# A change to a kernel

A Trainium2 kernel in raw Bass. Each change is traced through the code before it is run; then its result is given, and at the end why.

## The inputs

From the reference program:

~~~python
kernel_name = 'mk_conv_attn_hybrid_d4_conv_nhwc128_r4_fb3479'
~~~

The reference program's inputs, by name, type and shape:

~~~text
x: float32 [4, 16, 16, 32]
L0_conv_w_qkv: float32 [32, 96]
L0_conv_b_qkv: float32 [96]
L0_conv_w_dw: float32 [96, 1, 3, 3]
L0_conv_b_dw: float32 [96]
L0_conv_pconv_off_w: float32 [4, 8, 8, 3, 3]
L0_conv_w_off: float32 [4, 18, 32]
L0_conv_b_off: float32 [4, 18]
L0_conv_pconv_mask_w: float32 [8, 8, 3, 3]
L0_conv_w_mask: float32 [9, 32]
L0_conv_b_mask: float32 [9]
L0_conv_w_proj: float32 [32, 32]
L0_conv_b_proj: float32 [32]
L1_conv_reduction_kernel: float32 [32, 4]
L1_conv_attention_kernel: float32 [4, 4]
L1_conv_conv_kernels: float32 [4, 3, 3, 32, 32]
L1_conv_bias: float32 [4, 32]
L1_conv_bn_scale: float32 [32]
L1_conv_bn_bias: float32 [32]
L1_conv_bn_mean: float32 [32]
L1_conv_bn_var: float32 [32]
L2_attn_Wq: float32 [32, 32]
L2_attn_Wk: float32 [32, 32]
L2_attn_Wv: float32 [32, 32]
L2_ffn_router_w: float32 [32, 8]
L2_ffn_router_b: float32 [8]
L2_ffn_expert_w: float32 [8, 32, 32]
L2_ffn_expert_b: float32 [8, 32]
L3_attn_mask: bool [4, 1024]
L3_attn_wq_w: float32 [512, 32]
L3_attn_wq_b: float32 [512]
L3_attn_wk_w: float32 [512, 32]
L3_attn_wk_b: float32 [512]
L3_attn_wv_w: float32 [512, 32]
L3_attn_wv_b: float32 [512]
L3_attn_dense_w: float32 [32, 512]
L3_attn_dense_b: float32 [32]
L3_ffn_sigma: float32 [16]
L3_ffn_phi: float32 [1024, 16]
L3_ffn_M_u: float32 [4, 3, 32, 32]
L3_ffn_M_phi_plus: float32 [4, 16, 32, 32]
L3_ffn_M_phi_minus: float32 [4, 16, 32, 32]
L3_ffn_log_weights: float32 [4]
L3_ffn_gumbel: float32 [4]
~~~

## The kernel

This version passes the check below. Parts that the changes do not touch are left out, as marked.

~~~python
from contextlib import ExitStack
import concourse.bass as bass
from concourse import mybir
F32 = mybir.dt.float32
BF16 = mybir.dt.bfloat16
ALU = mybir.AluOpType
ACT = mybir.ActivationFunctionType
AX = mybir.AxisListType
P = 128
B, H, W, C = 4, 16, 16, 32
N = H * W
NH = N // P
T = B * NH
# ... lines 14 to 19 left out
HP, WP = H + 2, W + 2
E = 8
NHEAD, D = 16, 32
HG = NHEAD * D // P
# ... lines 24 to 26 left out
STU = 2 * NF * D + KU * D
DH = NHEAD * D
HCOLS = 2 * D + 2
ROUND = 1.5 * 2.0 ** 23
BANK = 512
CST = (("ident", P), ("bmask", B), ("base", NH * 2 * J), ("boff", NOFF), ("pidx", 2), ("cs", 2 * NH),
       ("tokidx", 2), ("lt4", 16), ("lt8", 64), ("neghalf", 8), ("quarter", NF), ("frac", NSC),
       ("fold", C), ("headsel", 64),
# ... lines 35 to 41 left out
L3 = (("dense", HG * D), ("denseb", D), ("wv", HG * P), ("bv", 3 * HG))
# ... lines 43 to 45 left out
TURN = (("cs_out", N), ("expand", NHEAD * D))
NPART = 3 * NHEAD
MQ, QK, LQ, SQ = (E * C + E) // 4, 2 * DH // 4, 3 * DH // 4, STU // 4
# ... lines 49 to 58 left out
        self.sem, self.names, self.said = semaphore, names.split(), 0
# ... lines 60 to 62 left out
    def step(self, name):
        assert self.names[self.said] == name, (self.names[self.said], name)
        self.said += 1
        return 1
def hybrid(nc, x_ch, cst_d, front_d, pw_d, l1_d, attk_d, l2_d, moe_d, moeb_d, l3w_d, l3b_d, l3_d, turn_d, sigma_d, stu_d, toep_d, parity_d, out, DBG=()):
    with ExitStack() as ctx:
# ... lines 69 to 109 left out
        kv = sb("kv", [P, 2 * (N + WP)])
# ... lines 111 to 155 left out
        ks_sb = sb("ks_sb", [P, HG * B * 2])
# ... lines 157 to 175 left out
        fk, vcs = arena[:, 0:4096], arena[:, 4096:4096 + T * HG * 4 * HCOLS]
# ... lines 177 to 197 left out
        ks_bd = late[:, 5128:5640]
        prob, prob_t = late[:, 6144:6144 + B * 3 * P], late[:, 7680:7680 + B * 3 * P]
        heads_of, cs_rows = [late[:, 4096 + h * DH:4096 + (h + 1) * DH] for h in range(NH)], late[:, 6144:6144 + N]
        den_cs, den, oc = late[:, 6912:6912 + N], late[:, 7168:7168 + P], late[:, 7936:7936 + 2 * N]
        head_sum = sb("head_sum", [P, 3 * NHEAD])
        fold2 = sb("fold2", [P, 2 * D])
# ... lines 204 to 216 left out
        ps = ctx.enter_context(nc.psum_tensor("ps", [P, 8, BANK], F32))
        d_x, d_cst, d_front, d_pw, d_l1, d_l2, d_moe, d_l3, d_stu, d_toep, d_parity, d_late, d_out = (
            sem("loaded_" + n) for n in ("x", "cst", "front", "pw", "l1", "l2", "moe", "l3", "stu", "toep", "parity", "late", "out"))
        v0 = Steps(sem("vector_front"), "spare neg1 pos1 ahead identb npidx base stats moments eps xg "
                   + "qdiag " + " ".join(f"q{t}" for t in range(TAPS)) + " qsum k0 s20 s21 s30 s31 "
                   + " ".join(f"k{t}" for t in range(1, TAPS)) + " ksum"
# ... lines 223 to 230 left out
                   "rstd50 rstd51")
        d_rows = sem("index_rows_stored")
        d_den = sem("loaded_denominators")
        d_moe_out, d_lin_out, d_stu_out = (sem(n + "_split_stored") for n in ("moe", "lin", "stu"))
        d_moe_in, d_lin_in, d_stu_in = (sem(n + "_split_loaded") for n in ("moe", "lin", "stu"))
        d_ix = tuple(sem(f"index_loaded_{i}") for i in range(3))
        s_bc = sem("index_spread")
        s_bce = sem("index_copied")
        s_oh = sem("onehot_ready")
        s_gp = sem("samples_in_psum")
        s_ge = sem("samples_copied")
        s_pv = sem("values_product")
        s_px = sem("attention_exp")
        s_oa = sem("onehot_distance")
        s_os = sem("onehot_by_scalar")
        def unit_steps(u):
            names = []
            if u >= 2:
                names += [f"logit{u - 2}", f"peak{u - 2}"]
            if u >= 1:
                names += [f"keys{u - 1}"]
            if u >= 2:
                names += [f"w4p{u - 2}", f"part{u - 2}"]
            if u >= 1:
                names += [f"dots{u - 1}"]
            if u >= 3:
                names += [f"mixed{u - 3}"]
            if u >= 1:
                names += [f"wdots{u - 1}"]
            return names
        L = T - 1
        v1 = Steps(sem("vector_units"), " ".join(n for u in range(T) for n in unit_steps(u))
                   + f" logit{L - 1} peak{L - 1} keys{L} dots{L} w4p{L - 1} wdots{L} logit{L} peak{L} values{L - 1} mixed{L - 2} mixed{L - 1} w4p{L} values{L} mixed{L} inv att")
        t1 = Steps(sem("tensor_corner_sums"), f"corners{L - 2}")
        t2 = Steps(sem("tensor_conv"), "attT proj poolred katt conv x2T")
        a2 = Steps(sem("scalar_conv"), "attT poolred kexp y1")
        v2 = Steps(sem("vector_conv"), "x1 stats moments eps xpad pool poolbd kmax kneg kinv katt mix0 mix1 mix2 mix3"
                   " mixbd0 mixbd1 mixbd2 bmix bsum binv bcent bshift x2 x2t")
        LN = "sum cen sq var eps ln "
        v3 = Steps(sem("vector_attn"), LN + "kc score0 " + " ".join(f"score{b + 1} first{b} second{b} neg{b}" for b in range(B - 1))
                   + f" first{B - 1} second{B - 1} neg{B - 1} sinv pt1 pt3 ctx x3")
        a3 = Steps(sem("scalar_attn"), "lnT qc vt " + " ".join(f"exp{b} exp{B + b}" for b in range(B)) + " pt0 pt2")
        t3 = Steps(sem("tensor_attn"), "lnT qc kc vt score0 score1 score2 score3 pt0 pt1 pt2 pt3 pv")
        v4 = Steps(sem("vector_moe"), "sum0 cen0 sq0 var0 eps0 sum1 cen1 sq1 var1 eps1 ln0 ph0 pr0 pl0 ln1 ph1 pr1 s2a pl1 s1b s2b "
                   + "rlog0 rdiff0 rgt0 rank0 rlog1 rdiff1 rgt1 rank1 rmax rsub chosen esel esum einv gated y0 ynorm0 x40 y1 ynorm1 x41")
# ... lines 276 to 288 stand in the diff
        vz = Steps(sem("vector_select"), "z zmax zneg zinv soft zgt zeq zeqlt zadd rank hard diff w lenp length win wrow wcol wpick nwpick")
        az = Steps(sem("scalar_select"), "exp")
        v6 = Steps(sem("vector_stu"), "sum0 cen0 sq0 var0 eps0 sum1 cen1 ln0 ph0 pr0 sq1 pl0 var1 eps1 ln1 ph1 pr1 pl1 s1b "
                   + " ".join(f"vm{t}" for t in range(T)) + " ar1 x5p1 x6a x6")
        a6 = Steps(sem("scalar_stu"), "pm0 pd0 s1a pm1 pd1 vp0 vp1 vp2 vp3 ar0 x5p0 vp4 vp5 vp6 vp7")
        t6 = Steps(sem("tensor_stu"), "st0 v0 v1 st1 " + " ".join(f"v{t}" for t in range(2, T)) + " out")
        block = ctx.enter_context(nc.Block())
        img = lambda ap: ap.rearrange("p (y x) -> p y x", y=H)
        qkvp = qkv_pad[:].rearrange("p (j y x) -> p j y x", j=3, y=HP)
        q_mid = q_flat[:, W + 1:W + 1 + N]
        q_st = q_stack.rearrange("p (s y x) -> p s y x", s=2, y=H)
        xp = x1_pad[:].rearrange("p (y x) -> p y x", y=HP)
        kvv = kv[:].rearrange("p (j n) -> p j n", j=2)
        tabv = table[:].rearrange("p (q r s n) -> p q r s n", q=2, r=3, s=B * G)
        ohv = onehot[:].rearrange("p (u q j n) -> p u q j n", u=2, q=2, j=J)
        ixb = [b.rearrange("p (j n) -> p j n", j=J) for b in (indexb[:, 0:J * P], indexb[:, J * P:], spare_index)]
        gv = gath.rearrange("p (r a s d) -> p r a s d", r=2, a=2, s=NH * J)
        tok = lambda ap: ap.rearrange("p (t c) -> p t c", t=T)
        tokhb = lambda ap: ap.rearrange("p (h b c) -> p h b c", b=B, h=NH)
        vcv = vcs.rearrange("p (t g r n) -> p t g r n", t=T, g=HG, r=4)
        fqv = fq.rearrange("p (g h b n) -> p g h b n", g=HG, h=NH, b=B)
        mcv = mcs.rearrange("p (g b s e) -> p g b s e", g=HG, b=B, s=2)
        NV = T // 2
        tce = lambda ap: ap.rearrange("p (t c e) -> p t c e", e=E, c=C)
        def half_of(ap, q):
            return ap.rearrange("p (q n) -> p q n", q=2)[:, q, :]
        def parts_of(q):
            return half_of(parts, q).rearrange("p (t r c) -> p t r c", r=4, c=C)
        def stacked_half(q):
            return ps[:, 6 + q, :].bitcast(BF16)[:, 0:BANK]
        tiles4 = lambda ap: ap.rearrange("p (t c) -> p t c", c=C)
        def small(q):
            return ps[:, 6 + q, 0:KU * BANK // 4], ps[:, 6 + q, KU * BANK // 4:]
        TILES = [(r * B + b, r, b) for q in range(2) for r in range(2) for b in (2 * q, 2 * q + 1)]
        arp = ar_v.rearrange("p (i r q n) -> p i r q n", i=KU, r=2, q=2)
        x5pv = x5p.rearrange("p (r q n) -> p r q n", r=2, q=2)
        EB = (3, 4, 6, 7, 5, 0)
        psb = [ps[:, i, :].bitcast(BF16) for i in range(2)]
        image_and_pair = lambda i: (i // 4 * 2 + i % 2, i // 2 % 2)
        AR_BANK = 4
        S_BANK, M_BANK = 6, 7
        lin_ps, moe_ps, stu_ps = ps[:, 2:4, 0:LQ], ps[:, M_BANK, 0:2 * MQ], ps[:, S_BANK, 0:SQ]
        dense_ps = ps[:, 0, :].rearrange("p (b n) -> p b n", b=2)[:, :, 0:P]
        corner_sums = ps[:, 4, 0:J * HC]
        lin3 = lin_parts[:].rearrange("p (t n) -> p t n", t=3)
# ... lines 334 to 339 left out
        def rep(ap, n):
            return ap.unsqueeze(len(ap.shape)).broadcast_to(list(ap.shape) + [n])
# ... lines 342 to 359 left out
        def keys_product(engine, u):
            q = q_tok[:, u * C:(u + 1) * C].rearrange("p (g d) -> p g d", g=G)
            return engine.tensor_tensor(
                out=prod_k.rearrange("p (g n d) -> p g n d", g=G, d=HC),
                in0=samples(u, 0).rearrange("p (g s) (n d) -> p g (s n) d", g=G, d=HC),
                in1=q.unsqueeze(2).broadcast_to([P, G, 4 * K2, HC]), op=ALU.mult)
        def values_product(engine, u, groups=range(G)):
            w = half_of(w4p[:], u % 2).rearrange("p (g s n) -> p g s n", g=G, s=K2)
            for g in groups:
                ins = engine.tensor_tensor(
                    out=prod_v[u % 2].rearrange("p (g d s n) -> p g d s n", g=G, d=HC, s=K2)[:, g],
                    in0=samples(u, 1).rearrange("p (g s) (d n) -> p g d s n", g=G, n=4)[:, g],
                    in1=w[:, g].unsqueeze(1).broadcast_to([P, HC, K2, 4]), op=ALU.mult)
# ... lines 373 to 381 left out
        def heads_products(hg):
            return ps[:, 4 + hg, 0:B * HCOLS].rearrange("p (b n) -> p b n", b=B)
        @block.sync
        def _(sp):
# ... lines 386 to 394 left out
            for j, rows in QUARTERS:
                at = slice(j * QK, (j + 1) * QK)
                sp.dma_start(lin_raw[rows, 0:QK], l3w_d[0:C, at]).then_inc(d_l3, 16)
                sp.dma_start(lin_raw[rows, LQ:LQ + QK], l3b_d[0:1, at].broadcast_to([C, QK])).then_inc(d_l3, 16)
# ... lines 399 to 406 left out
            for u in range(1, T):
                for part in range(PARTS):
# ... lines 409 to 411 left out
                    sp.dma_start(ixb[u % 3][:, js, :].rearrange("p j n -> p (j n)"),
                                 rows_d[u * J:(u + 1) * J, :][js].rearrange("j n -> (j n)").unsqueeze(0).broadcast_to([P, J // PARTS * P]))\
# ... lines 414 to 444 left out
            sp.dma_start(late[0:2 * D, 3072:3072 + N], turn_d[0:2 * D, 0:N]).then_inc(d_late, 16)
            sp.dma_start(late[2 * D:P, 3072:3072 + N], turn_d[0:2 * D, 0:N]).then_inc(d_late, 16)
# ... lines 447 to 458 left out
            for b in range(B):
                first, second = (slice((2 * b + s) * NHEAD, (2 * b + s + 1) * NHEAD) for s in range(2))
                sp.dma_start(cs_rows[first, :], turn_d[0:NHEAD, 0:N]).then_inc(d_den, 16)
                sp.dma_start(cs_rows[second, :], turn_d[D:D + NHEAD, 0:N]).then_inc(d_den, 16)
                sp.dma_start(heads_of[0][first.start:second.stop, :], turn_d[2 * NHEAD:4 * NHEAD, N:N + DH]).then_inc(d_den, 16)
                sp.dma_start(heads_of[1][first, :], turn_d[NPART:NPART + NHEAD, N:N + DH]).then_inc(d_den, 16)
                sp.dma_start(heads_of[1][second, :], turn_d[0:NHEAD, N:N + DH]).then_inc(d_den, 16)
            sp.wait_ge(t5.sem, t5["kv3"])
# ... lines 467 to 471 left out
        def _(pool_e):
# ... lines 473 to 475 left out
            nc.gpsimd.memset(kv[:], 0.0).then_inc(g0.sem, g0.step("kvpad"))
# ... lines 477 to 495 left out
            nc.gpsimd.tensor_copy(fold2[0:2 * D, 0:D], c["fold"][0:2 * D, :]).then_inc(g0.sem, g0.step("folda"))
            pool_e.wait_ge(g0.sem, g0["folda"])
            nc.gpsimd.tensor_copy(fold2[2 * D:P, D:2 * D], c["fold"][2 * D:P, :]).then_inc(g0.sem, g0.step("foldb"))
# ... lines 499 to 512 left out
            for name, v, before in (("rstd3", v4, (g0, "ones")), ("rstd4", v5, (g0, "gated")), ("rstd5", v6, (g0, "rstd41"))):
# ... lines 514 to 519 left out
                if v is v4:
                    pool_e.wait_ge(a4.sem, a4["experts"])
                    pool_e.wait_ge(v4.sem, v4["esel"])
                    nc.gpsimd.tensor_tensor(out=tce(gated[:, NV * E * C:]),
                                            in0=experts.rearrange("p (t e c) -> p t c e", e=E, c=C),
                                            in1=chosen[:].rearrange("p (t e) -> p t e", e=E)[:, NV:].unsqueeze(2)
                                            .broadcast_to([P, T - NV, C, E]), op=ALU.mult).then_inc(g0.sem, g0.step("gated"))
        @block.scalar
        def _(act):
# ... lines 529 to 540 left out
            for j, (name, src) in enumerate((("q", ps[:, 0, 0:N]), ("k", ps[:, 1, 0:N]), ("v", ps[:, 4, 0:N]))):
                act.wait_ge(t0.sem, t0[name])
                nc.scalar.activation(qkvp[:, j, 1:1 + H, 1:1 + W], img(src), ACT.Identity, bias=f["bqkv"][:, j:j + 1])\
# ... lines 544 to 582 left out
            nc.scalar.activation(kvv[:, 1, 0:N], ps[:, 5, 0:N], ACT.Identity, bias=f["bdw"][:, 2:3])\
# ... lines 584 to 601 left out
            def unit_exp(u):
                act.wait_ge(v1.sem, v1[f"peak{u}"])
                at = (u % NH * B + u // NH) * G
                for g in range(G):
                    ins = nc.scalar.activation(pexp[:, g * K2:(g + 1) * K2], logit[:, g * K2:(g + 1) * K2], ACT.Exp,
                                               scale=-1.0, bias=peak[:, g:g + 1], accum_out=psum_[:, at + g:at + g + 1])
# ... lines 608 to 611 left out
            nc.scalar.activation(hat1, away, ACT.Abs, bias=neg1[:]).then_inc(a0.sem, a0.step("hat1a"))
            act.wait_ge(a0.sem, a0["hat1a"])
            nc.scalar.activation(hats.rearrange("p (n z) -> p n z", z=2)[:, :, 1], hat1, ACT.Relu,
                                 bias=pos1[:], scale=-1.0).then_inc(a0.sem, a0.step("hat1"))
# ... lines 616 to 618 left out
            def weights_prepared(u):
                if u == 0:
                    act.wait_ge(d_l3, 9 * 16)
                    bias = lin_raw[:, LQ:LQ + QK]
                    nc.scalar.activation(bias, bias, ACT.Identity, bias=pos1[:]).then_inc(aw.sem, aw.step("bias"))
# ... lines 624 to 635 left out
            def distances(u):
# ... lines 637 to 639 left out
                nc.scalar.activation(ohv[:, u % 2, 1, J - OWN:, :], ixb[u % 3][:, J - OWN:, :], ACT.Abs, bias=npidx[:])\
                    .then_inc(s_oa, 1)
            def own_one_hots(u):
                act.wait_ge(s_oa, u)
                nc.scalar.activation(ohv[:, u % 2, 1, J - OWN:, :], ohv[:, u % 2, 1, J - OWN:, :], ACT.Relu,
                                     bias=pos1[:], scale=-1.0).then_inc(s_os, 1)
# ... lines 646 to 662 left out
            nc.scalar.activation(pool_red[:].rearrange("p (b c) -> p b c", b=B), rep(ps[0:4, 2, 0:B], C), ACT.Relu).then_inc(a2.sem, a2.step("poolred"))
            act.wait_ge(vz.sem, vz["zneg"])
            nc.scalar.activation(soft[:], zsel[:], ACT.Exp, bias=zmax[:], accum_out=zsum[:])\
                .then_inc(az.sem, az.step("exp"))
            act.wait_ge(v2.sem, v2["kneg"])
            nc.scalar.activation(kexp[:], ps[:, 3, 0:4], ACT.Exp, scale=1.0 / 30.0, bias=kmax[:], accum_out=ksum_[:])\
# ... lines 669 to 671 left out
            nc.scalar.activation(y1, ps[:, 4, 0:N], ACT.Relu, bias=bshift[:], scale=bn_inv[:])\
# ... lines 673 to 675 left out
            for k in range(NF // 2):
                ins = nc.scalar.activation(stu_raw[:, k * D:(k + 1) * D], stu_ps[:, k * D:(k + 1) * D], ACT.Copy,
                                           scale=sig4[:, k:k + 1])
            ins.then_inc(aw.sem, aw.step("scaled"))
            copy(stu_raw[:, NF // 2 * D:], stu_ps[:, NF // 2 * D:], aw, "taps")
# ... lines 681 to 689 left out
            sc = score.rearrange("p (b k) -> p b k", b=B)
            pr = prob.rearrange("p (b k) -> p b k", b=B)
            for b, h in ((b, h) for b in range(B) for h in range(NH)):
                t = h * B + b
                if h == 0:
                    act.wait_ge(v3.sem, v3[f"neg{b}"])
                keys = slice(0, P) if h == 0 else slice(P, 3 * P)
                nc.scalar.activation(pr[:, b, keys], sc[:, b, keys], ACT.Exp, bias=smax[:, t:t + 1],
                                     accum_out=ssum[:, t:t + 1]).then_inc(a3.sem, a3.step(f"exp{t}"))
            for b in (0, 2):
                act.wait_ge(t3.sem, t3[f"pt{b}"])
                copy(prob_t[:, b * 3 * P:(b + 1) * 3 * P], ps[:, b, 0:3 * P], a3, f"pt{b}")
            split(stu3, 2, stu_ps, "sl", "s2")
            def middle(v, a, q):
                act.wait_ge(v.sem, v[f"pr{q}"])
                copy(parts_of(q)[:, :, 1, :], tiles4(half_of(lsq, q)), a, f"pm{q}")
                copy(parts_of(q)[:, :, 3, :], parts_of(q)[:, :, 0, :], a, f"pd{q}")
            middle(v4, a4, 0)
            middle(v4, a4, 1)
            act.wait_ge(t4.sem, t4["st0"])
            act.wait_ge(v4.sem, v4["s2a"])
            copy(stack1[:, 0:BANK], stacked_half(0), a4, "s1a")
            act.wait_ge(v4.sem, v4["rlog1"])
            copy(experts.rearrange("p (t n) -> p t n", t=T - NV), ps[:, NV:, 0:E * C], a4, "experts")
            act.wait_ge(v4.sem, v4["rsub"])
            nc.scalar.activation(rexp[:], rexp[:], ACT.Exp).then_inc(a4.sem, a4.step("rexp"))
            middle(v5, a5, 0)
            act.wait_ge(t5.sem, t5["st0"])
            copy(stack1[:, 0:BANK], stacked_half(0), a5, "s1a")
            middle(v5, a5, 1)
            for t in range(T):
                h = t // B
                act.wait_ge(t5.sem, t5[f"k{t}"])
                nc.scalar.activation(fk[:, t * BANK:(t + 1) * BANK], ps[:, 2 * t % 8, :], ACT.Exp, bias=neg1[:])\
                    .then_inc(a5.sem, a5.step(f"ek{t}"))
                act.wait_ge(t5.sem, t5[f"v{t}"])
                copy(vcv[:, t, :, :, 0:D], ps[:, (2 * t + 1) % 8, :].rearrange("p (g r n) -> p g r n", g=HG, r=4), a5, f"vc{t}",
                     c["cs"][:, 2 * h:2 * h + 1])
            def heads_copied(hg):
                copy(mcv[:, hg].rearrange("p b s e -> p b (s e)"), heads_products(hg)[:, :, 0:2 * D], a5, f"kv{hg}")
            for i in range(8):
                act.wait_ge(t5.sem, t5[f"q{i}"])
                nc.scalar.activation(fq[:, i * BANK:(i + 1) * BANK], ps[:, i % 4, :], ACT.Exp, bias=neg1[:])\
                    .then_inc(a5.sem, a5.step(f"eq{i}"))
                if i == 3:
# ... lines 735 to 741 stand in the diff
            act.wait_ge(t6.sem, t6["st0"])
            copy(stack1[:, 0:BANK], stacked_half(0), a6, "s1a")
            middle(v6, a6, 1)
            for i, (t, _, _) in enumerate(TILES):
                act.wait_ge(t6.sem, t6[f"v{i}"])
                copy(v_sum.rearrange("p (k t e) -> p k t e", k=NF, t=T)[:, :, t, :],
                     ps[:, 2 * (i % 3), :].rearrange("p (k e) -> p k e", k=NF), a6, f"vp{i}")
                if i == 3:
                    taps, by_parity = small(0)
                    copy(arp[:, :, :, 0, :], taps.rearrange("p (i r n) -> p i r n", i=KU, r=2), a6, "ar0")
                    copy(x5pv[:, :, 0, :], by_parity.rearrange("p (r n) -> p r n", r=2), a6, "x5p0")
        @block.vector
        def _(dve):
            nv = nc.vector
            def layernorm(src, v, pool_step):
                X = tok(src)
                nv.reduce_sum(lsum[:], X, axis=AX.X).then_inc(v.sem, v.step("sum"))
                dve.wait_ge(v.sem, v["sum"])
                nv.scalar_tensor_tensor(out=tok(lcen), in0=rep(lsum[:], C), scalar=-1.0 / C, in1=X,
                                        op0=ALU.mult, op1=ALU.add).then_inc(v.sem, v.step("cen"))
                dve.wait_ge(v.sem, v["cen"])
                nv.tensor_tensor(out=lsq, in0=lcen, in1=lcen, op=ALU.mult).then_inc(v.sem, v.step("sq"))
                dve.wait_ge(v.sem, v["sq"])
                nv.reduce_sum(lvar[:], tok(lsq), axis=AX.X).then_inc(v.sem, v.step("var"))
                dve.wait_ge(v.sem, v["var"])
                nv.tensor_scalar(var_eps[:], lvar[:], 1.0 / C, 1e-5, ALU.mult, ALU.add).then_inc(v.sem, v.step("eps"))
                dve.wait_ge(g0.sem, g0[pool_step])
                nv.tensor_tensor(out=tok(ln[:]), in0=tok(lcen), in1=rep(rstd[:], C), op=ALU.mult)\
                    .then_inc(v.sem, v.step("ln"))
            def less_mean(src, v, q):
                xq = tiles4(half_of(src, q))
                nv.reduce_sum(half_of(lsum[:], q), xq, axis=AX.X).then_inc(v.sem, v.step(f"sum{q}"))
                dve.wait_ge(v.sem, v[f"sum{q}"])
                nv.scalar_tensor_tensor(out=tiles4(half_of(lcen, q)), in0=rep(half_of(lsum[:], q), C), scalar=-1.0 / C,
                                        in1=xq, op0=ALU.mult, op1=ALU.add).then_inc(v.sem, v.step(f"cen{q}"))
            def variance(v, q):
                squares(v, q)
                mean_square(v, q)
            def squares(v, q):
                cen = half_of(lcen, q)
                dve.wait_ge(v.sem, v[f"cen{q}"])
                nv.tensor_tensor(out=half_of(lsq, q), in0=cen, in1=cen, op=ALU.mult).then_inc(v.sem, v.step(f"sq{q}"))
            def mean_square(v, q):
                dve.wait_ge(v.sem, v[f"sq{q}"])
                nv.reduce_sum(half_of(lvar[:], q), tiles4(half_of(lsq, q)), axis=AX.X).then_inc(v.sem, v.step(f"var{q}"))
# ... lines 787 to 789 left out
            def normalised(v, q, power_step):
                lnq = tiles4(half_of(ln[:], q))
                dve.wait_ge(g0.sem, g0[f"{power_step}{q}"])
                nv.tensor_tensor(out=lnq, in0=tiles4(half_of(lcen, q)), in1=rep(half_of(rstd[:], q), C), op=ALU.mult)\
# ... lines 794 to 816 left out
            nv.tensor_tensor(out=base[:].rearrange("p (h n) -> p h n", h=NH),
                             in0=c["base"].rearrange("p (h n) -> p h n", h=NH),
                             in1=c["boff"][:, 0:2 * J].unsqueeze(1).broadcast_to([P, NH, 2 * J]), op=ALU.add)\
# ... lines 820 to 866 left out
            nv.tensor_tensor(out=hbn(pos), in0=off[:, :, :, 0:2 * J],
                             in1=base[:].rearrange("p (h n) -> p h n", h=NH).unsqueeze(2).broadcast_to([P, NH, B, 2 * J]),
                             op=ALU.add).then_inc(v0.sem, v0.step("pos"))
            nv.tensor_tensor(out=hbn(gate_m[:]), in0=off[:, :, :, 2 * J:],
                             in1=c["boff"][:, 2 * J:].unsqueeze(1).unsqueeze(1).broadcast_to([P, NH, B, K2]), op=ALU.add)\
# ... lines 872 to 911 left out
            def weights(u):
# ... lines 913 to 915 left out
                nv.tensor_tensor(out=half_of(w4p[:], u % 2).rearrange("p (n k) -> p n k", k=4),
                                 in0=w4[:, u * J * 4:(u + 1) * J * 4].rearrange("p (n k) -> p n k", k=4),
                                 in1=rep(pexp[:], 4), op=ALU.mult).then_inc(v1.sem, v1.step(f"w4p{u}"))
# ... lines 919 to 986 left out
            for u in range(T):
                if u == 0:
# ... lines 989 to 998 left out
                    nv.tensor_copy(mask_x[:].rearrange("p (t g k) -> p t g k", t=T, g=G),
                                   gate_m[:].rearrange("p (t k) -> p t k", t=T).unsqueeze(2).broadcast_to([P, T, G, K2]))\
# ... lines 1001 to 1005 left out
                if u == 0:
# ... lines 1007 to 1009 left out
                    nv.tensor_tensor(out=hv[:, :, 0, :], in0=hv[:, :, 0, :], in1=rep(mask_x[:], 2), op=ALU.mult)\
                        .then_inc(v0.sem, v0.step("hatm"))
                    dve.wait_ge(v0.sem, v0["hatm"])
                    nv.tensor_tensor(out=w4[:].rearrange("p (n y z) -> p n y z", y=2, z=2), in0=rep(hv[:, :, 0, :], 2),
                                     in1=hv[:, :, 1, :].unsqueeze(2).broadcast_to([P, T * J, 2, 2]), op=ALU.mult)\
# ... lines 1015 to 1019 left out
            nv.tensor_tensor(out=att[:].rearrange("p (n d) -> p n d", d=HC), in0=att[:].rearrange("p (n d) -> p n d", d=HC),
                             in1=rep(pinv[:], HC), op=ALU.mult).then_inc(v1.sem, v1.step("att"))
# ... lines 1022 to 1056 left out
            for i in range(3):
                taps = slice(3 * i, 3 * i + 3)
                nv.tensor_tensor(out=wmix_bd.rearrange("p (t b o) -> p t b o", t=K2, b=B)[:, taps],
                                 in0=wmix.rearrange("p (t o) -> p t o", t=K2)[:, taps].unsqueeze(2)
                                 .broadcast_to([P, 3, B, C]),
                                 in1=rep(c["bmask"].unsqueeze(1).broadcast_to([P, 3, B]), C), op=ALU.mult)\
# ... lines 1063 to 1079 left out
            sj = soft[:].unsqueeze(1).broadcast_to([P, NSC, NSC])
            z44 = lambda ap: ap.rearrange("p (i j) -> p i j", i=NSC)
            nv.tensor_tensor(out=z44(zgt[:]), in0=sj, in1=rep(soft[:], NSC), op=ALU.is_gt)\
                .then_inc(vz.sem, vz.step("zgt"))
            nv.tensor_tensor(out=z44(zeq[:]), in0=sj, in1=rep(soft[:], NSC), op=ALU.is_equal)\
# ... lines 1085 to 1108 left out
            nv.tensor_scalar(wpick[:].rearrange("p (r e) -> p r e", r=4),
                             c["fold"].unsqueeze(1).broadcast_to([P, 4, C]), wcol[:], None, ALU.mult)\
# ... lines 1111 to 1122 left out
            for b in range(B + 1):
# ... lines 1124 to 1128 left out
                if b:
                    dve.wait_ge(v3.sem, v3[f"score{b - 1}"])
                    nv.reduce_max(sx[:, 0, b - 1:b], sc[:, b - 1, 0:P], axis=AX.X).then_inc(v3.sem, v3.step(f"first{b - 1}"))
# ... lines 1132 to 1142 left out
            nv.tensor_tensor(out=tok(ctx_n), in0=tok(ps[:, 4, 0:N]), in1=rep(sinv[:], C), op=ALU.mult)\
# ... lines 1144 to 1162 left out
            def ranked(q):
# ... lines 1164 to 1167 left out
                lj, li = te(logits).unsqueeze(2).broadcast_to([P, T // 2, E, E]), rep(te(logits), E)
# ... lines 1169 to 1171 left out
                nv.tensor_tensor(out=by_tile(gt), in0=by_tile(eq), in1=ahead[:].unsqueeze(1).broadcast_to([P, T // 2, E * E]),
# ... lines 1173 to 1180 left out
            nv.tensor_tensor(out=te(rexp[:]), in0=te(rlog[:]), in1=rep(rmax[:], E), op=ALU.subtract)\
# ... lines 1182 to 1191 left out
            nv.tensor_tensor(out=tce(gated[:, 0:NV * E * C]),
                             in0=ps[:, 0:NV, 0:E * C].rearrange("p t (e c) -> p t c e", e=E),
                             in1=te(chosen[:])[:, 0:NV].unsqueeze(2).broadcast_to([P, NV, C, E]), op=ALU.mult)\
                .then_inc(v4.sem, v4.step("gated"))
            def experts_sum(q):
# ... lines 1197 to 1202 left out
                nv.tensor_tensor(out=tiles4(y), in0=tiles4(y), in1=rep(half_of(rsum[:], q), C), op=ALU.mult)\
                    .then_inc(v4.sem, v4.step(f"ynorm{q}"))
                dve.wait_ge(v4.sem, v4[f"ynorm{q}"])
                nv.tensor_tensor(out=half_of(x4t, q), in0=half_of(x3t, q), in1=y, op=ALU.add).then_inc(v4.sem, v4.step(f"x4{q}"))
                dve.wait_ge(v4.sem, v4[f"x4{q}"])
            experts_sum(0)
            less_mean(x4t, v5, 0)
            variance(v5, 0)
            experts_sum(1)
            normalised(v5, 0, "rstd4")
            less_mean(x4t, v5, 1)
            low(v5, a5, 0)
            variance(v5, 1)
            dve.wait_ge(a5.sem, a5["s1a"])
            nv.tensor_copy(stack2[0:2 * C, 0:BANK], stacked_half(0)[0:2 * C, :]).then_inc(v5.sem, v5.step("s2a"))
            for h in range(NH):
                nv.tensor_copy(vcs.rearrange("p (h n k) -> p h n k", h=NH, k=HCOLS)[:, h, :, 2 * D:],
                               c["cs"][:, 2 * h:2 * h + 2].unsqueeze(1).broadcast_to([P, B * HG * 4, 2]))\
                    .then_inc(v5.sem, v5.step(f"cs{h}"))
            normalised(v5, 1, "rstd4")
            low(v5, a5, 1)
            for t in range(T):
                if t == 1:
                    dve.wait_ge(t5.sem, t5["st1"])
                    nv.tensor_copy(stack1[:, BANK:], stacked_half(1)).then_inc(v5.sem, v5.step("s1b"))
                    nv.tensor_copy(stack2[0:2 * C, BANK:], stacked_half(1)[0:2 * C, :]).then_inc(v5.sem, v5.step("s2b"))
                h = t // B
                blk = slice(t * BANK, (t + 1) * BANK)
                dve.wait_ge(a5.sem, a5[f"ek{t}"])
                nv.scalar_tensor_tensor(out=fk[:, blk], in0=fk[:, blk], scalar=1.0, in1=ps[:, 2 * t % 8, :],
                                        op0=ALU.min, op1=ALU.max).then_inc(v5.sem, v5.step(f"fk{t}"))
                dve.wait_ge(a5.sem, a5[f"vc{t}"])
                nv.tensor_scalar(vcv[:, t, :, :, D:2 * D], ps[:, (2 * t + 1) % 8, :].rearrange("p (g r n) -> p g r n", g=HG, r=4),
                                 c["cs"][:, 2 * h + 1:2 * h + 2], None, ALU.mult).then_inc(v5.sem, v5.step(f"vs{t}"))
            def query_features(i):
                blk = slice(i * BANK, (i + 1) * BANK)
                dve.wait_ge(a5.sem, a5[f"eq{i}"])
                nv.scalar_tensor_tensor(out=fq[:, blk], in0=fq[:, blk], scalar=1.0, in1=ps[:, i % 4, :],
                                        op0=ALU.min, op1=ALU.max).then_inc(v5.sem, v5.step(f"fq{i}"))
            for i in range(4):
                query_features(i)
            nv.tensor_tensor(out=x4d.rearrange("p (b h c) -> p h b c", b=B, h=NH), in0=tokhb(x4t),
                             in1=p3["denseb"].unsqueeze(1).unsqueeze(1).broadcast_to([P, NH, B, D]),
                             op=ALU.add).then_inc(v5.sem, v5.step("bias"))
            nv.memset(head_sum[:], 0.0).then_inc(v5.sem, v5.step("headz"))
# ... lines 1248 to 1265 stand in the diff
            dve.wait_ge(t5.sem, t5["dsum"])
            nv.tensor_scalar(den, ps[:, 5, 0:P], 1e-5, None, ALU.add).then_inc(v5.sem, v5.step("deps"))
            dve.wait_ge(v5.sem, v5["deps"])
            nv.reciprocal(den, den).then_inc(v5.sem, v5.step("dinv"))
            for i in range(8):
                b, pair = image_and_pair(i)
                q = fqv[:, 2 * pair:2 * pair + 2, :, b, :]
                dve.wait_ge(t5.sem, t5[f"ex{i}"])
                nv.tensor_tensor(out=q, in0=q, in1=ps[:, EB[i % len(EB)], :].rearrange("p (g h n) -> p g h n", g=2, h=NH),
                                 op=ALU.mult).then_inc(v5.sem, v5.step(f"qn{i}"))
            def turned(q):
                dve.wait_ge(t5.sem, t5[f"out{q}"])
                nv.tensor_tensor(out=oc[:, q * N:(q + 1) * N], in0=ps[:, 1 + q, 0:N], in1=turns["cs_out"], op=ALU.mult)\
                    .then_inc(v5.sem, v5.step(f"oc{q}"))
            def centred(q):
                xq = half_of(x5t, q)
                dve.wait_ge(t5.sem, t5[f"fold{q}"])
                by_image = lambda ap: ap.rearrange("p (b h c) -> p b h c", b=2, h=NH)
                nv.tensor_tensor(out=by_image(xq), in0=by_image(half_of(x4d, q)),
                                 in1=ps[:, (0, 3)[q], 0:P].rearrange("p (h b c) -> p b h c", b=2, h=NH), op=ALU.add)\
                    .then_inc(v5.sem, v5.step(f"x5{q}"))
                dve.wait_ge(v5.sem, v5[f"x5{q}"])
                less_mean(x5t, v6, q)
            dve.wait_ge(d_late, 48)
            turned(0)
            centred(0)
            turned(1)
            variance(v6, 0)
            centred(1)
            normalised(v6, 0, "rstd5")
            squares(v6, 1)
            low(v6, a6, 0)
            mean_square(v6, 1)
            normalised(v6, 1, "rstd5")
            low(v6, a6, 1)
            dve.wait_ge(t6.sem, t6["st1"])
            nv.tensor_copy(stack1[:, BANK:], stacked_half(1)).then_inc(v6.sem, v6.step("s1b"))
            for i, (t, _, _) in enumerate(TILES):
                dve.wait_ge(t6.sem, t6[f"v{i}"])
                nv.tensor_copy(v_diff.rearrange("p (k t e) -> p k t e", k=NF, t=T)[:, :, t, :],
                               ps[:, 2 * (i % 3) + 1, :].rearrange("p (k e) -> p k e", k=NF))\
                    .then_inc(v6.sem, v6.step(f"vm{i}"))
            taps, by_parity = small(1)
            nv.tensor_copy(arp[:, :, :, 1, :], taps.rearrange("p (i r n) -> p i r n", i=KU, r=2)).then_inc(v6.sem, v6.step("ar1"))
# ... lines 1310 to 1312 left out
            for parity_of in range(2):
                cols = slice(parity_of * B * D, (parity_of + 1) * B * D)
# ... lines 1315 to 1318 left out
        def _(pe):
# ... lines 1320 to 1337 left out
            def taps_of(j, out_ap, diagonals, first, taps):
                for t in taps:
                    at = (t - first) * P
                    ins = mm(out_ap, diagonals[:, at:at + P], qkvp[:, j, t // 3:t // 3 + H, t % 3:t % 3 + W],
                             start=t == first, stop=t == K2 - 1)
# ... lines 1343 to 1375 left out
            def index_group(i):
                if i >= 3:
                    pe.wait_ge(s_bce, i - 2)
                for q in range(4):
                    ins = mm(ps[:, IB[i % 3], q * P:(q + 1) * P],
                             index[:, 4 * i + q:4 * i + q + 1].broadcast_to([P, P]), identb[:])
# ... lines 1382 to 1400 left out
            def weights_prepared(u):
# ... lines 1402 to 1411 left out
                def values_by_dense(r):
                    if r:
                        pe.wait_ge(tw.sem, tw[f"wd{r - 1}"])
                    rows, at = slice(r * D, (r + 1) * D), slice(r * D, (r + 1) * D)
                    for hg in range(HG):
                        out = slice(hg * C, (hg + 1) * C)
                        dense = p3["dense"][rows, hg * D:(hg + 1) * D]
                        mm(dense_ps[out, 0, at], p3["wv"][rows, hg * P:hg * P + C], dense)
                        ins = mm(dense_ps[out, 1, at], p3["bv"][rows, 3 * hg:3 * hg + 1].broadcast_to([D, C]), dense)
# ... lines 1421 to 1428 left out
                elif u == "selection":
# ... lines 1430 to 1434 left out
                    for j, rows in QUARTERS:
                        at = NF * D + j % 2 * 256
                        mm(ps[rows, S_BANK, 0:256], (wpick if j < 2 else nwpick)[:, 0:C], stu[:, at:at + 256], start=False)
                    for j, rows in QUARTERS:
                        at = 2 * NF * D + j * 24
# ... lines 1440 to 1550 left out
            def mixed_values(b):
# ... lines 1552 to 1554 left out
                first, second = (ps[:, 4, (h * B + b) * C:(h * B + b + 1) * C] for h in range(NH))
                mm(first, blk(0), vals(0))
# ... lines 1557 to 1574 left out
            def two_passes(out_ap, first, second, tokens_first=True):
                (l0, r0), (l1_, r1) = first, second
# ... lines 1577 to 1592 left out
                    pe.wait_ge(v4.sem, v4["s2b"])
                ins = two_passes(ps[:, t, 0:E * C + E], (stack1[:, ts], moe_w1[:]), (stack2[0:BK, ts], moe_w2[0:BK, :]))
                if t % 4 == 3:
                    ins.then_inc(t4.sem, t4.step(f"experts{t // 4}"))
            pe.wait_ge(a4.sem, a4["experts"])
            occupied_after(v4, ("rlog1", 4), ("rank1", 4), ("esel", 4), ("gated", 4), ("y0", 4), bank=4)
            occupied_after(v5, ("sum0", 4), ("eps0", 4), bank=4)
            occupied_after(v4, ("y1", 3), bank=4)
            occupied_after(v5, ("ln0", 3), ("pr0", 2), bank=4)
            stack_half(v5, a5, t5, 0)
            occupied(3, 4)
            pe.wait_ge(a5.sem, a5["s1a"])
            pe.wait_ge(v5.sem, v5["s2a"])
            pe.wait_ge(d_lin_in, 7 * 16)
            for t in range(T):
                ts = slice(t * P, (t + 1) * P)
                if t == 2:
                    stack_half(v5, a5, t5, 1)
                if t == 3:
                    pe.wait_ge(v5.sem, v5["s2b"])
                if t >= 4:
                    pe.wait_ge(v5.sem, v5[f"vs{t - 4}"])
                for j, name, bank in ((1, "k", 2 * t % 8), (2, "v", (2 * t + 1) % 8)):
                    w = slice(j * DH, (j + 1) * DH)
                    two_passes(ps[:, bank, :], (stack1[:, ts], w1[:, w]), (stack2[0:BK, ts], w2[0:BK, w]))\
                        .then_inc(t5.sem, t5.step(f"{name}{t}"))
            def queries(hg):
                w = slice(hg * P, (hg + 1) * P)
                for half in range(2):
                    i, ts = 2 * hg + half, slice(half * BANK, (half + 1) * BANK)
                    if i >= 4:
                        pe.wait_ge(v5.sem, v5[f"fq{i - 4}"])
                    elif half == 0:
                        pe.wait_ge(v5.sem, v5[f"vs{4 + hg}"])
                    two_passes(ps[:, i % 4, :], (w1[:, w], stack1[:, ts]), (w2[0:BK, w], stack2[0:BK, ts]))\
                        .then_inc(t5.sem, t5.step(f"q{i}"))
            def keys_values(hg):
                for b in range(B):
                    for h in range(NH):
                        t = h * B + b
                        for r in range(4):
                            at = t * BANK + hg * P + r * D
                            ins = mm(ps[r * D:(r + 1) * D, 4 + hg, b * HCOLS:(b + 1) * HCOLS], fk[:, at:at + D],
                                     vcv[:, t, hg, r, :], start=h == 0, stop=h == NH - 1)
                ins.then_inc(t5.sem, t5.step(f"kv{hg}"))
# ... lines 1638 to 1649 stand in the diff
                             fqv[:, hg, :, b, :], start=hg == 0, stop=hg == HG - 1)
            ins.then_inc(t5.sem, t5.step("den"))
            pe.wait_ge(v5.sem, v5["dcs"])
            for b in range(B):
                rows = slice(b * 2 * NHEAD, (b + 1) * 2 * NHEAD)
                for h in range(NH):
                    ins = mm(ps[rows, 5, 0:P], head_sum[rows, (1 - h) * NHEAD:(3 - h) * NHEAD], den_cs[rows, h * P:(h + 1) * P],
                             start=h == 0, stop=h == NH - 1)
            ins.then_inc(t5.sem, t5.step("dsum"))
            occupied(4, 2)
            pe.wait_ge(a5.sem, a5["kv3"])
            pe.wait_ge(g0.sem, g0["foldb"])
            pe.wait_ge(v5.sem, v5["dinv"])
            def expand(*which):
                for i in which:
                    if i >= len(EB):
                        pe.wait_ge(v5.sem, v5[f"qn{i - len(EB)}"])
                for k in range(2):
                    for h in range(NH):
                        at, done = (k * NH + h) * P, []
                        for i in which:
                            b, pair = image_and_pair(i)
                            rows, hg = slice(b * 2 * NHEAD, (b + 1) * 2 * NHEAD), 2 * pair + k
                            done.append(mm(ps[:, EB[i % len(EB)], at:at + P], heads_of[h][rows, hg * P:(hg + 1) * P], den[rows, :]))
                for i, ins in zip(which, done):
                    ins.then_inc(t5.sem, t5.step(f"ex{i}"))
            def outputs(first):
                half, pair = first // 4, image_and_pair(first)[1]
                pe.wait_ge(v5.sem, v5[f"qn{first + 1}"])
                for hg in (2 * pair, 2 * pair + 1):
                    for b in (2 * half, 2 * half + 1):
                        n, rows = hg * B + b, slice(b % 2 * 2 * D, (b % 2 + 1) * 2 * D)
                        ins = mm(ps[rows, 1 + half, 0:N], mcs[:, n * 2 * D:(n + 1) * 2 * D],
                                 fqv[:, hg, :, b, :], start=hg == 0, stop=hg == HG - 1)
                if pair:
                    ins.then_inc(t5.sem, t5.step(f"out{half}"))
            expand(0, 1)
            expand(2, 3)
            expand(4, 5)
            outputs(0)
            expand(6, 7)
            outputs(2)
            def fold(q):
                pe.wait_ge(v5.sem, v5[f"oc{q}"])
                for h in range(NH):
                    at = q * N + h * P
                    ins = mm(ps[:, (0, 3)[q], h * 2 * D:(h + 1) * 2 * D], oc[:, at:at + P], fold2[:])
                ins.then_inc(t5.sem, t5.step(f"fold{q}"))
# ... lines 1698 to 1719 left out
            for i, (_, r, b) in enumerate(TILES):
# ... lines 1721 to 1728 left out
                for out_ap, w in ((taps, slice(2 * NF * D, STU)),
                                  (ps[:, 2 * (i % 3), :], slice(0, NF * D)), (ps[:, 2 * (i % 3) + 1, :], slice(NF * D, 2 * NF * D))):
# ... lines 1731 to 1754 left out
def kernel(**inputs):
# ... lines 1756 to 1762 left out
    def rows(v, n=P):
        return np.broadcast_to(np.asarray(v, f32).reshape(1, -1), (n, np.size(v)))
# ... lines 1765 to 1783 left out
    cst = pack(CST, {
# ... lines 1785 to 1793 left out
        "headsel": (np.arange(NHEAD)[None, None] == np.arange(HG)[None, :, None] * 4 + p[:, None, None] // D).reshape(P, -1),
# ... lines 1795 to 1832 left out
    l3 = pack(L3, {"dense": a["L3_attn_dense_w"].T.reshape(HG, P, D).transpose(1, 0, 2).reshape(P, -1),
                   "denseb": rows(a["L3_attn_dense_b"]),
                   "wv": np.tile(a["L3_attn_wv_w"].reshape(HG, P, 1, C).transpose(1, 0, 2, 3), (1, 1, 4, 1)).reshape(P, -1),
                   "bv": np.repeat(a["L3_attn_wv_b"].reshape(HG, P).T, 3, 1)})
# ... lines 1837 to 1840 left out
    ex[0:NPART] = np.arange(NPART)[:, None] % NHEAD == np.arange(DH)[None, :] // D
    turn = pack(TURN, {"cs_out": turn_rows(D), "expand": ex})
# ... lines 1843 to 1868 left out
~~~

## The check

Each version is built for the chip and then run in the instruction-level simulator with its race detector on. The run must end, and the outputs must be finite and agree with the reference within bounds. A version can fail by a data race, a semaphore race, a deadlock, NaN or inf, wrong values, a read of memory that it has not written, or a refusal by the build. The simulator fills memory that was never written with NaN and refuses most reads of bytes that still belong to an earlier tile.

## Change 1, to the kernel above

~~~diff
--- before.py
+++ after.py
@@ -276,13 +276,13 @@
         a4 = Steps(sem("scalar_moe"), "pm0 pd0 pm1 pd1 s1a experts rexp")
         t4 = Steps(sem("tensor_moe"), "st0 st1 experts0 experts1")
         v5 = Steps(sem("vector_linear"), "sum0 cen0 sq0 var0 eps0 ln0 ph0 pr0 sum1 cen1 pl0 sq1 var1 eps1 s2a cs0 cs1 ln1 ph1 pr1 pl1 fk0 vs0 s1b s2b "
-                   + " ".join(f"fk{t} vs{t}" for t in range(1, T)) + " fq0 fq1 fq2 fq3 bias headz heads ks ksb fq4 fq5 fq6 fq7 "
+                   + " ".join(f"fk{t} vs{t}" for t in range(1, T)) + " fq0 fq1 fq2 fq3 bias headz heads ks0 ksb0 fq4 fq5 fq6 fq7 ks1 ksb1 "
                    + "dcs deps dinv "
                    + " ".join(f"qn{i}" for i in range(8)) + " oc0 x50 oc1 x51")
         a5 = Steps(sem("scalar_linear"), "pm0 pd0 s1a pm1 pd1 " + " ".join(f"ek{t} vc{t}" for t in range(T))
                    + " eq0 eq1 eq2 eq3 kv0 kv1 eq4 eq5 eq6 eq7 kv2 kv3")
         t5 = Steps(sem("tensor_linear"), "st0 k0 v0 k1 v1 st1 " + " ".join(f"k{t} v{t}" for t in range(2, T))
-                   + " q0 q1 q2 q3 kv0 kv1 kv2 kv3 q4 q5 q6 q7 den dsum "
+                   + " q0 q1 q2 q3 kv0 kv1 q4 q5 kv2 q6 q7 kv3 den dsum "
                    + "ex0 ex1 ex2 ex3 ex4 ex5 ex6 ex7 out0 fold0 out1 fold1")
         tw = Steps(sem("tensor_weights"), "wd0 wd1 wd2 wd3 m1 m2 l1 l2 sel s1 s2")
         aw = Steps(sem("scalar_weights"), "bias nident mh wv lh mm ml lm ll scaled taps sh sm sl")
@@ -735,7 +735,7 @@
                     for hg in (0, 1):
                         act.wait_ge(t5.sem, t5[f"kv{hg}"])
                         heads_copied(hg)
-            act.wait_ge(v5.sem, v5["ks"])
+            act.wait_ge(t5.sem, t5["kv3"])
             heads_copied(2)
             heads_copied(3)
             middle(v6, a6, 0)
@@ -1248,18 +1248,22 @@
             dve.wait_ge(v5.sem, v5["headz"])
             nv.tensor_tensor(out=head_sum[:, NHEAD:2 * NHEAD], in0=c["fold"][:, 0:NHEAD], in1=c["fold"][:, NHEAD:2 * NHEAD], op=ALU.add)\
                 .then_inc(v5.sem, v5.step("heads"))
-            dve.wait_ge(t5.sem, t5["kv3"])
-            dve.wait_ge(a5.sem, a5["kv1"])
-            nv.tensor_copy(ks_sb[:].rearrange("p (g b s) -> p g b s", g=HG, b=B),
-                           ps[:, 4:8, 0:B * HCOLS].rearrange("p g (b n) -> p g b n", b=B)[:, :, :, 2 * D:])\
-                .then_inc(v5.sem, v5.step("ks"))
-            dve.wait_ge(v5.sem, v5["ks"])
-            nv.tensor_tensor(out=ks_bd.rearrange("p (g n h) -> p g n h", g=HG, h=NHEAD),
-                             in0=rep(ks_sb[:].rearrange("p (g n) -> p g n", g=HG), NHEAD),
-                             in1=c["headsel"].rearrange("p (g h) -> p g h", g=HG).unsqueeze(2)
-                             .broadcast_to([P, HG, 2 * B, NHEAD]), op=ALU.mult).then_inc(v5.sem, v5.step("ksb"))
+            def key_sums_spread(q):
+                first, last = 2 * q, 2 * q + 2
+                dve.wait_ge(t5.sem, t5[f"kv{last - 1}"])
+                nv.tensor_copy(ks_sb[:].rearrange("p (g b s) -> p g b s", g=HG, b=B)[:, first:last],
+                               ps[:, 4 + first:4 + last, 0:B * HCOLS].rearrange("p g (b n) -> p g b n", b=B)[:, :, :, 2 * D:])\
+                    .then_inc(v5.sem, v5.step(f"ks{q}"))
+                dve.wait_ge(v5.sem, v5[f"ks{q}"])
+                nv.tensor_tensor(out=ks_bd.rearrange("p (g n h) -> p g n h", g=HG, h=NHEAD)[:, first:last],
+                                 in0=rep(ks_sb[:].rearrange("p (g n) -> p g n", g=HG)[:, first:last], NHEAD),
+                                 in1=c["headsel"].rearrange("p (g h) -> p g h", g=HG)[:, first:last].unsqueeze(2)
+                                 .broadcast_to([P, 2, 2 * B, NHEAD]), op=ALU.mult).then_inc(v5.sem, v5.step(f"ksb{q}"))
+            key_sums_spread(0)
             for i in range(4, 8):
                 query_features(i)
+            dve.wait_ge(a5.sem, a5["kv1"])
+            key_sums_spread(1)
             dve.wait_ge(d_den, 5 * B * 16)
             dve.wait_ge(t5.sem, t5["den"])
             nv.tensor_tensor(out=den_cs, in0=ps[:, 4, 0:N], in1=cs_rows, op=ALU.mult).then_inc(v5.sem, v5.step("dcs"))
@@ -1638,12 +1642,15 @@
             queries(0)
             queries(1)
             pe.wait_ge(v5.sem, v5[f"vs{T - 1}"])
+            keys_values(0)
+            keys_values(1)
+            queries(2)
+            keys_values(2)
+            queries(3)
+            keys_values(3)
             for hg in range(HG):
-                keys_values(hg)
-            queries(2)
-            queries(3)
-            pe.wait_ge(v5.sem, v5["ksb"])
-            for hg in range(HG):
+                if hg % 2 == 0:
+                    pe.wait_ge(v5.sem, v5[f"ksb{hg // 2}"])
                 pe.wait_ge(v5.sem, v5[f"fq{2 * hg + 1}"])
                 for b in range(B):
                     ins = mm(ps[b * 32:(b + 1) * 32, 4, 0:N], ks_bd[:, (hg * B + b) * 32:(hg * B + b + 1) * 32],
~~~

### Trace

1. The diff, hunk by hunk.
   - `v5` names: `ks ksb` becomes `ks0 ksb0` before `fq4` and `ks1 ksb1` after `fq7`.
   - `t5` names: `kv0 kv1 q4 q5 kv2 q6 q7 kv3 den`.
   - Scalar: the wait before `heads_copied(2)` moves from `v5["ks"]` to `t5["kv3"]` (PSUM banks 6, 7).
   - Vector: one copy of banks 4 to 7 into `ks_sb`, and one product into `ks_bd`, become two halves. `dve.wait_ge(a5.sem, a5["kv1"])` now stands before the second half only.
   - Tensor: `keys_values` and `queries` are interleaved; the single wait on `ksb` becomes `ksb0` at hg 0 and `ksb1` at hg 2.

2. Do the step names match the emission order?
   - Tensor emits q0 to q3, kv0, kv1, q4, q5, kv2, q6, q7, kv3, den, which is the list.
   - Vector emits fq0 to fq3, bias, headz, heads, ks0, ksb0, fq4 to fq7, ks1, ksb1, dcs, which is the list.
   - Scalar still emits eq0 to eq3, kv0, kv1, eq4 to eq7, kv2, kv3.
   The asserts in `Steps.step` hold.

3. Can the three engines wait in a circle?
   - Tensor's q4 waits `fq0`, q5 `fq1`, q6 `fq2`, q7 `fq3`. Vector issues all four before its wait on `t5["kv1"]`, and tensor reaches kv1 needing only `vs7` beyond q0 to q3.
   - Scalar waits kv0 and kv1 after eq3, then q4 to q7, then kv3.
   - Vector's second half waits `a5["kv1"]` and `t5["kv3"]`; kv3 follows q7, which needs only `fq3`.
   - The den loop at hg 2 waits `ksb1`, behind kv3, and at hg 3 `fq7`, behind q7.
   No circle.

4. Shapes of the halves. For q = 0, `first:last` is 0:2; the `ks_sb` view is [128, 2, 4, 2] and the source is banks 4 and 5, columns 64 to 65 of each 66-column group, also [128, 2, 4, 2]. The product writes [128, 2, 8, 16], columns 0 to 255 of `ks_bd`; in0 is [128, 2, 8] repeated 16 times, and in1 broadcasts to [128, 2, 8, 16]. For q = 1 the columns are 256 to 511. The den operand `ks_bd[:, (hg * B + b) * 32:...]` covers 0 to 255 for hg 0 and 1, so `ksb0` covers what hg 0 and 1 read, and `ksb1` the rest. The operands are legal for VectorE: one PSUM input in the copy, SBUF inputs in the product. `ks_bd` at `late` 5128 to 5639 begins after `heads_of`, which ends at 5120.

5. Banks of the interleaved products. `keys_values(hg)` writes bank 4 + hg and `queries(2)`, `queries(3)` write banks 0 to 3. Before q4 overwrites bank 0, tensor waits `fq0`, and `fq0` itself follows `eq0`, so both readers of that bank are finished. The same holds for q5 to q7. kv2 and kv3 write banks 6 and 7, whose previous v tiles ended at `vs7`, which tensor waited for. These close.

6. Who reads bank 4 after kv0? Scalar: `heads_copied(0)` after `t5["kv0"]`, ending in `a5["kv0"]`. Vector: the copy `ks0`, reading `ps[:, 4:6, ...]` after `t5["kv1"]`. The removed code had `dve.wait_ge(a5.sem, a5["kv1"])` before its copy, so vector's read followed scalar's. Question: does another line place them in order now? Before `ks0`, vector's latest scalar dependency is `eq3`, through `fq3`. In scalar's program `eq3` comes just before the waits for kv0 and kv1. So `eq3` being done says nothing of `heads_copied(0)` or `heads_copied(1)`. In the other direction, scalar waits only `t5["kv0"]` and `t5["kv1"]`, not `ks0`. Both engines are released by kv1 onto bank 5, on all four quadrants, and may be in bank 4 as well. The Trainium skill's PSUM page says that two different engines on one bank and quadrant at once raise a collision, reads against reads included. Nothing orders these reads.

7. Next, the overwrite of bank 4. The den loop at hg 0 runs `mm(ps[b * 32:(b + 1) * 32, 4, 0:N], ..., start=hg == 0, ...)`, four writes covering 128 partitions and columns 0 to 255 of bank 4. `heads_copied(0)` reads columns 0 to 63 of each 66-column group there, so the bytes overlap. Waits before it: `ksb0` and `fq1`; earlier on tensor, `fq3` (for q7) and `vs7`.
   - `ksb0` follows `ks0`, `t5["kv1"]` and, by the vector queue, `fq3`.
   - `fq3` follows `eq3`, which precedes scalar's kv0 copy.
   - Tensor's own `pe.wait_ge(a5.sem, a5["kv3"])` stands after `dsum`, too late.
   - `a5["kv1"]` now first reaches tensor through `ksb1`, at hg 2; hg 1 waits only `fq3`.
   So no chain of waits leads from scalar's copy of bank 4 to the hg 0 write. Before the change the chain was `a5["kv1"]`, `ks`, `ksb`, tensor. It is broken: a PSUM write against an unordered read of the same bytes. In time the copy would normally have ended, since q4 to kv3 lie between, but time is not a wait.

8. Banks 6 and 7. Scalar used to wait for `ks` before `heads_copied(2)`, so that vector's read came first. Now it waits `t5["kv3"]`, and vector's `ks1` copy also waits `t5["kv3"]` plus `a5["kv1"]`, which is an earlier scalar step. Scalar after eq7 and vector after fq7 are both released by kv3 and both read bank 6, then bank 7. Nothing orders kv2 and kv3 on scalar with `ks1`. This is the same kind of conflict as step 6, and here both engines are likely to be waiting already: tensor finishes kv3's 32 small matmuls after q7, and both readers may start at its completion.

9. Remaining places. `dsum` writes bank 5 after `dcs`, which follows den and so `ksb1` and `a5["kv1"]`; scalar's bank 5 read is covered. `expand` starts after `a5["kv3"]` and `dinv`, and `dinv` follows `ks1` on vector, so banks 6 and 7 are free for it. `ks_sb` halves are disjoint and each is waited for by its own product.

10. Weighing. Names, shapes and progress hold. Three pairs have lost their order: scalar against vector reads on banks 4 and 5, the same on banks 6 and 7, and the den write at hg 0 against scalar's read of bank 4. The lost links are the early `a5["kv1"]` wait and scalar's `ks` wait. Values would probably come out right in time, so the forecast is that the race detector reports unordered PSUM accesses first.

Verdict before the run: it fails with a data race (chance of passing: 4 in 100).

### Result

The version failed with a data race.

~~~text
PsumBankConflict: PSUM bank conflict (core 0): DVE READ(ps) and the earlier Activation READ(ps) both use PSUM bank 4, partitions 0-31, and nothing orders them: the earlier instruction is Activation instruction #202 and engine DVE is only synchronized with Activation instructions through #201.
Prior Instruction I-679 : ACT Activation wait:S[tensor_linear]>=23 out=[dt.float32@indexb_set+1536:[[4608, 128], [1, 256]]] in=[dt.float32@ps_set+2048:[[4096, 128], [66, 4], [1, 64]], 0, 1, 0] func=ActivationFunctionType.Copy  update:S[scalar_linear]++1
Current Instruction I-1324 : DVE TensorCopy wait:S[tensor_linear]>=24 out=[dt.float32@ks_sb_set:[[32, 128], [1, 16]]] in=[dt.float32@ps_set+2112:[[4096, 128], [512, 2], [66, 4], [1, 2]]]  update:S[vector_linear]++1
~~~

## Trying a fix

Step 6 found it: Activation I-679, the bank 4 copy of `heads_copied(0)`, and DVE I-1324, `ks0`, are unordered. Steps 7 and 8 name the siblings. The `a5["kv1"]` wait must precede `key_sums_spread(0)`, and scalar must wait for `ks1` before `heads_copied(2)`.

~~~diff
--- before.py
+++ after.py
@@ -736,5 +736,5 @@
                         act.wait_ge(t5.sem, t5[f"kv{hg}"])
                         heads_copied(hg)
-            act.wait_ge(t5.sem, t5["kv3"])
+            act.wait_ge(v5.sem, v5["ks1"])
             heads_copied(2)
             heads_copied(3)
@@ -1260,8 +1260,8 @@
                                  in1=c["headsel"].rearrange("p (g h) -> p g h", g=HG)[:, first:last].unsqueeze(2)
                                  .broadcast_to([P, 2, 2 * B, NHEAD]), op=ALU.mult).then_inc(v5.sem, v5.step(f"ksb{q}"))
+            dve.wait_ge(a5.sem, a5["kv1"])
             key_sums_spread(0)
             for i in range(4, 8):
                 query_features(i)
-            dve.wait_ge(a5.sem, a5["kv1"])
             key_sums_spread(1)
             dve.wait_ge(d_den, 5 * B * 16)
~~~

Vector reads banks 4 and 5 after scalar, and `ksb0` carries that order to the den write. Scalar reads banks 6 and 7 after `ks1`, which follows `kv3`. No circle arises: scalar's kv0 and kv1 copies need no `ks` step, and `ks1` needs only `fq7`. The remaining risk is storage: `eq4` to `eq7` now write `fq` while kv2 and kv3 may still read `fk` and `vcs`, and the line placing `fq` is not printed. Chance of passing: 85 in 100.

The patched version passed the check.

The run confirms that both hunks together build, end and pass; neither was tested alone, and the patched version was not run on a chip. The patch cures the fault and keeps the split, giving up the overlap of `ks0` with scalar's kv0 and kv1 copies, and of `heads_copied(2)` with `ks1`. The forecast's "`ks1` needs only `fq7`" is false: it also needs `kv3` and `a5["kv1"]`. The `fq` storage risk rested on a left-out line; no fault showed.

## Why change 1 failed

The deciding rule is in the message and in the Trainium skill's PSUM page: two engines in one bank and quadrant at once collide, reads against reads included, with an error status and mostly wrong data. Before the change, vector's wait for `a5["kv1"]` ahead of the single copy and scalar's wait for `ks` protected these reads. On a chip the two copies collide when both access one bank and quadrant at the same time.

The trace in hindsight. The forecast before the first run was right, and step 6 decided it.

Step 5 is false in part. It says of banks 6 and 7 "whose previous v tiles ended at `vs7`". The k tiles go to the even banks, `2 * t % 8`, so bank 6 last held k7, and only bank 7 held a v tile, v7. The conclusion stands: `fk7`, which waits for `ek7` and is the last reader of k7, precedes `vs7` on vector. The "32 small matmuls" of step 8 hold when recounted: 4 images, 2 halves, 4 heads.

The races of steps 7 and 8 were never reported, since the check stopped at bank 4. The patched version has neither: `a5["kv1"]` precedes `ks0` and so `ksb0`, and `ks1` precedes `heads_copied(2)`.

To carry over. When one PSUM access is split into parts, check for each part that a chain of waits orders it, one way or the other, with every access by another engine to the same bank and quadrant. This includes two readers released by the same matmul step, and a later write that reached its order with a reader through the wait that was moved.
